# A change to a kernel

A Trainium2 kernel in raw Bass. Each change is traced through the code before it is run; then its result is given, and at the end why.

## The inputs

The reference program's inputs, by name, type and shape:

~~~text
x: float32 [128, 64, 128]
adj: int32 [128, 64, 64]
L0_gnn_W: float32 [128, 128]
L0_gnn_a: float32 [1, 256]
L0_ffn_Wq_pk: float32 [128, 1024]
L0_ffn_pk_keys: float32 [2, 128, 8, 64]
L0_ffn_Wq: float32 [128, 1024]
L0_ffn_keys_table: float32 [131072, 128]
L0_ffn_values_table: float32 [131072, 128]
L0_ffn_Wo: float32 [1024, 128]
L1_gnn_W_msg: float32 [128, 128]
L1_gnn_W_upd: float32 [128, 128]
L1_gnn_bias: float32 [128]
L1_ffn_attention_mask: float32 [8, 1, 1, 2048]
L1_ffn_wr: float32 [128, 1]
L1_ffn_br: float32 [1]
L1_ffn_w1: float32 [128, 512]
L1_ffn_b1: float32 [512]
L1_ffn_w2: float32 [512, 128]
L1_ffn_b2: float32 [128]
~~~

## The kernel

This version passes the check below. Parts that the changes do not touch are left out, as marked.

~~~python
from contextlib import ExitStack
import numpy as np
import concourse.bass as bass
from concourse import mybir
ALU = mybir.AluOpType
ACT = mybir.ActivationFunctionType
AX = mybir.AxisListType
F32 = mybir.dt.float32
U32 = mybir.dt.uint32
U8 = mybir.dt.uint8
I32 = mybir.dt.int32
P = 128
G = 64
D = 128
H = 8
TOPK = 16
NKEY = 128
DK = 64
HID = 512
HC = HID // P
KEPT = 31
SLOTS = 4
ROW_GROUPS = ((0, 5), (5, 11), (11, TOPK))
NG = len(ROW_GROUPS)
SIDE_HEAD = H - 1
SIDE = 4
SIDE_GROUPS = ((SIDE, 8), (8, 12), (12, TOPK))
ROW_BYTES = 2 * D * 4
SP_FETCHES = [(j, q, q + 32) for j in range(2) for q in range(0, P, 32)] + [(3, 0, 32), (3, 32, 64)]
ACT_FETCHES = ([(2, q, q + 12) for q in range(0, 120, 12)] + [(2, 120, P)]
               + [(3, q, q + 12) for q in range(64, 124, 12)] + [(3, 124, P)])
SP_ROWS = sum(q1 - q0 for _, q0, q1 in SP_FETCHES)
ACT_ROWS = sum(q1 - q0 for _, q0, q1 in ACT_FETCHES)
assert SP_ROWS + ACT_ROWS == SIDE * P
TURNS = H * NG
HALF = HC // 2
QUAD = 4
EPS = 1e-5
NEG_EDGE = -1.0e9
NEG_CAUSAL = -1.0e30
NEG_TAKEN = -3.0e38
GELU_C = 1.5957691216057308
GELU_A = 0.044715
BLOCKS = ((0, 1, 0, 8), (1, 1, 0, 4), (2, 2, 0, 2), (4, 4, 0, 1),
          (0, 1, 8, 8), (1, 1, 4, 4), (2, 2, 2, 3), (4, 4, 1, 2), (8, 8, 0, 1))
CAND = sum(ni * nj for _, ni, _, nj in BLOCKS)
NEAR = sum(ni * nj for _, ni, _, nj in BLOCKS[:4])
PLACE = 2.0 ** 15
class Tile:
    def __init__(self, i, p):
        self.i, self.p, self.n = i, p, i * 2 + p
    def next(self):
        return Tile(self.i, 1) if self.p == 0 else Tile(self.i + 1, 0)
    def prev(self):
        return Tile(self.i, 0) if self.p == 1 else Tile(self.i - 1, 1)
class Steps:
    def __init__(self, eng, sem):
        self.eng, self.sem, self.count = eng, sem, 0
    def mark(self, ins):
        self.count += 1
        ins.then_inc(self.sem, 1)
    def settle(self):
        self.eng.wait_ge(self.sem, self.count)
    def then(self, ins):
        self.mark(ins)
        self.settle()
    def restart(self):
        self.settle()
        self.eng.sem_clear(self.sem)
        self.count = 0
def pool_groups(h):
    return SIDE_GROUPS if h == SIDE_HEAD else ROW_GROUPS
def build(nc, x, adj, gat_wT, gat_a, wq_pk, keysT, wq, table, wo, w_msg, w_upd, bias, wr, br, w1, b1, w2, b2, out):
    TILES = x.shape[0] // P
    ctx = ExitStack()
    with ctx:
        def sb(name, shape, dt=F32):
            return ctx.enter_context(nc.sbuf_tensor(name, shape, dt))
        def bank(name):
            return ctx.enter_context(nc.psum_tensor(name, [P, 4, P], F32))
        def sem(name):
            return ctx.enter_context(nc.semaphore(name))
        def sems(name, n):
            return [sem(f"{name}{i}") for i in range(n)]
        ident = sb("ident", [P, P])
        ident_g = sb("ident_g", [P, G])
        before_g = sb("before_g", [P, G])
        before = sb("before", [P, P])
# ... lines 89 to 116 left out
        qT = sb("qT", [P, 2, H, P])
        row_idx = sb("row_idx", [P, 2, H, TOPK], U32)
        row_w = sb("row_w", [P, 2, H, TOPK])
        out_sb = sb("out_sb", [P, 2, D])
        ln_stats = sb("ln_stats", [P, 4, 6])
        ln_mv = sb("ln_mv", [P, 4, 2])
        ln_ve = sb("ln_ve", [P, 4])
        ln_log = sb("ln_log", [P, 4])
        ln_r0 = sb("ln_r0", [P, 4])
        ln_c = sb("ln_c", [P, 4])
        ln_r = sb("ln_r", [P, 4])
        xn = sb("xn", [P, 4, D])
        xnT = sb("xnT", [P, 4, P])
        gh_sb = sb("gh_sb", [P, D])
        ghT_sb = sb("ghT_sb", [P, P])
        no_edge = sb("no_edge", [P, G], I32)
        edge_raw = sb("edge_raw", [P, G])
        edge = sb("edge", [P, G])
        gat_negmax = sb("gat_negmax", [P, 1])
        gat_sum = sb("gat_sum", [P, 1])
        gat_rsum = sb("gat_rsum", [P, 1])
        gat_p = sb("gat_p", [P, P])
        gat_pT_sb = sb("gat_pT_sb", [P, P])
        qpT = sb("qpT", [P, H, P])
        best = sb("best", [P, 2 * QUAD, 2, TOPK])
        best_u = sb("best_u", [P, QUAD, 2, TOPK], U32)
        left = sb("left", [P, 4, NKEY])
        pair_left = sb("pair_left", [P, QUAD, CAND])
        top_s = sb("top_s", [P, QUAD, TOPK])
        top_u = sb("top_u", [P, QUAD, TOPK], U32)
        top_place = sb("top_place", [P, QUAD, TOPK])
        apart = sb("apart", [P, QUAD, TOPK // 2, CAND])
        row_f = sb("row_f", [P, QUAD, TOPK])
        top_d = sb("top_d", [P, QUAD, TOPK])
        top_e = sb("top_e", [P, QUAD, TOPK])
        top_sum = sb("top_sum", [P, QUAD])
        top_rsum = sb("top_rsum", [P, QUAD])
        rows = sb("rows", [P, SLOTS, TOPK, 2 * D])
        side = sb("side", [P, SIDE, 2 * D])
        side_f = sb("side_f", [P, SIDE])
        side_at = sb("side_at", [SIDE, 2, P], U32)
        table_bytes = table.bitcast(U8).flatten()
        diag = sb("diag", [P, 2, TOPK, P])
        kT_sb = sb("kT_sb", [P, 2, P])
        kv_sb = sb("kv_sb", [P, 4, 2 * D])
        at_sm = sb("at_sm", [P, 2, P])
        at_negmax = sb("at_negmax", [P, 2])
        at_sum = sb("at_sum", [P, 2])
        at_rsum = sb("at_rsum", [P, 2])
        at_p = sb("at_p", [P, 2, P])
        at_pn = sb("at_pn", [P, 2, P])
        at_pT_sb = sb("at_pT_sb", [P, 2, P])
        at_oT_sb = sb("at_oT_sb", [P, H, P])
        x2 = sb("x2", [P, D])
        x3 = sb("x3", [P, D])
        mh_sb = sb("mh_sb", [P, D + 1])
        deg_c = sb("deg_c", [P, 3])
        upd_b = sb("upd_b", [P, D])
        node_sum = sb("node_sum", [P, D])
        wts = sb("wts", [P, G])
        wts_tmp = sb("wts_tmp", [P, G])
        own_w = sb("own_w", [P, 1])
        rank_gt = sb("rank_gt", [P, 1])
        rank_eq = sb("rank_eq", [P, 1])
        rank = sb("rank", [P, 1])
        scale_w = sb("scale_w", [P, 1])
        hid = sb("hid", [P, HC, P])
        hid_q = sb("hid_q", [P, HC, P])
        hid_a = sb("hid_a", [P, HC, P])
        hid_e = sb("hid_e", [P, HC, P])
        hid_g = sb("hid_g", [P, HC, P])
        y_sb = sb("y_sb", [P, D])
        ps_kv = [bank(f"ps_kv{i}") for i in range(2)]
        ps_sim = [bank(f"ps_sim{i}") for i in range(2)]
        ps_at = bank("ps_at")
        ps_c = bank("ps_c")
        ps_hid = bank("ps_hid")
        ps_pair = ctx.enter_context(nc.psum_tensor("ps_pair", [P, 2 * QUAD, G], F32))
        gat_consts_loaded = sem("gat_consts_loaded")
        consts_loaded = sem("consts_loaded")
        consts_made = sem("consts_made")
        consts_spread = sem("consts_spread")
        x_loaded = sems("x_loaded", 2)
        adj_loaded = sems("adj_loaded", 2)
        inputs_used = sem("inputs_used")
        stored = sems("stored", 2)
        var_ready = sems("var_ready", 4)
        rstd_ready = sems("rstd_ready", 4)
        xn_ready = sems("xn_ready", 4)
        xnT_psum = sems("xnT_psum", 4)
        xnT_ready = sems("xnT_ready", 4)
        gat_h = sem("gat_h")
        gat_h_sb = sem("gat_h_sb")
        gat_e = sem("gat_e")
        gat_e_sb = sem("gat_e_sb")
        gat_max = sem("gat_max")
        gat_exp = sem("gat_exp")
        gat_pT = sem("gat_pT")
        gat_pT_done = sem("gat_pT_done")
        gat_o = sem("gat_o")
        q_psum = sem("q_psum")
        q_copied = sem("q_copied")
        sim_ready = sem("sim_ready")
        sim_used = sem("sim_used")
        top_ready = sem("top_ready")
        top_exp = sem("top_exp")
        choice_ready = sem("choice_ready")
        rows_landed = [sems(f"rows_landed{h}_", NG) for h in range(H)]
        side_cols = sem("side_cols")
        side_psum = sem("side_psum")
        side_ready = sem("side_ready")
        sp_landed = sem("sp_landed")
        act_landed = sem("act_landed")
        side_done = sem("side_done")
        side_go = sem("side_go")
        pool_go = sem("pool_go")
        diag_ready = sem("diag_ready")
        kv_done = sem("kv_done")
        kv_copied = sem("kv_copied")
        at_kT = sem("at_kT")
        at_kT_done = sem("at_kT_done")
        at_s = sem("at_s")
        at_max = sem("at_max")
        at_exp = sem("at_exp")
        at_norm = sem("at_norm")
        at_pT = sem("at_pT")
        at_pT_done = sem("at_pT_done")
        at_oT = sem("at_oT")
        at_oT_done = sem("at_oT_done")
        mem_out = sem("mem_out")
        msg_h = sem("msg_h")
        msg_h_sb = sem("msg_h_sb")
        msg_sum = sem("msg_sum")
        ffn_in = sem("ffn_in")
        hid_ready = sem("hid_ready")
        hid_square = sem("hid_square")
        gelu_arg = sem("gelu_arg")
        gelu_exp = sem("gelu_exp")
        gelu_ready = sem("gelu_ready")
        ffn_out = sem("ffn_out")
        out_ready = sem("out_ready")
        vec_steps = sem("vec_steps")
        vec_go = sem("vec_go")
        act_steps = sem("act_steps")
        GAT_CONSTS = [(a_cols[:, :], gat_a), (gat_w_sb[:, :], gat_wT)]
        CONSTS = [
            (wq_pk_sb[:, :], wq_pk), (keys_sb[0:DK, :, 0, :], keysT[0:DK]), (keys_sb[DK:P, :, 1, :], keysT[DK:P]),
            (wq_sb[:, :], wq), (wo_sb[:, :, :], wo.rearrange("(h d) n -> d h n", d=D)),
            (w_msg_sb[:, :], w_msg), (w_upd_sb[:, :], w_upd), (bias_sb[:, :], bias.partition_broadcast(P)),
            (wr_col[:, :], wr), (br_sb[:, :], br.partition_broadcast(P)), (w1_sb[:, :], w1),
            (b1_sb[:, :], b1), (w2_sb[:, :, :], w2.rearrange("(c p) n -> p c n", p=P)),
            (b2_sb[:, :], b2.partition_broadcast(P)),
        ]
        MEMSETS = 10
        POOL_CONSTS = MEMSETS + 3
        SPREAD = 10
        T_NORM0, T_PROJECT, T_EDGES, T_SOFTMAX, T_MIX, T_NORM1, T_QUERIES = 1, 2, 3, 4, 5, 6, 7
        T_WO, T_NORM2, T_MESSAGES, T_SUMS, T_NORM3, T_HIDDEN, T_OUT = 4, 9, 10, 11, 12, 13, 15
        T_SIMS = (8, 9, 11, 13)
        T_MORE_QUERIES = (20, 21)
        T_KEYS = (8, 10, 12, 14)
        T_PAIRS = (12, 16)
        T_SIDE = 20
        T_FETCHES = (0, 1, 2, 4, 5, 6, 7, 8, 9, 10, 11, 12, 15, 16, 17, 18, 19)
        def pair_at(prev, t, turn):
            k = turn // 6 - 1
            return (t, k, turn % 6) if k >= 0 else (prev, H // 2 - 1, turn % 6)
        block = ctx.enter_context(nc.Block())
        def addresses(kind, t, j, q0, q1):
            _, picks = nc.values_load_multi_w_load_instructions(
                side_at[j:j + 1, t.p, q0:q1], engines=(kind,), min_val=0, max_val=(H * NKEY * NKEY - 1) * ROW_BYTES,
                skip_runtime_bounds_check_because="it is made of two keys' numbers and a head's")
            return picks
        def fetch(queue, j, q, at):
            return queue.dma_start(side[q:q + 1, j, :].bitcast(U8), table_bytes[bass.ds(at, ROW_BYTES)].unsqueeze(0))
        @block.sync
        def _(sp):
            def load(t):
                sp.dma_start(x_in[:, t.p, :], x[bass.ds(t.n * P, P), :]).then_inc(x_loaded[t.p], 16)
                sp.dma_start(adj_in[:, t.p, :], adj[bass.ds(t.n * P, P), :]).then_inc(adj_loaded[t.p], 16)
            def side_rows(t):
                sp.wait_ge(side_ready, t.n + 1)
                sp.wait_ge(side_done, t.n + 1)
                sp.sem_inc(side_go, 1)
                for j, q0, q1 in SP_FETCHES:
                    picks = addresses(mybir.EngineType.SP, t, j, q0, q1)
                    for q in range(q0, q1):
                        fetch(sp, j, q, picks[q - q0]).then_inc(sp_landed, 16)
            def load_after(t):
                sp.wait_ge(inputs_used, t.n + 1)
                load(Tile(t.i + 1, t.p))
            def store(t):
                sp.wait_ge(out_ready, t.n + 1)
                sp.dma_start(out[bass.ds(t.n * P, P), :], out_sb[:, t.p, :]).then_inc(stored[t.p], 16)
            sp.sem_inc(stored[0], 16)
            sp.sem_inc(stored[1], 16)
            load(Tile(0, 0))
            for dst, src in GAT_CONSTS:
                sp.dma_start(dst, src).then_inc(gat_consts_loaded, 16)
            sp.wait_ge(consts_made, 1)
            for dst, src in CONSTS:
                sp.dma_start(dst, src).then_inc(consts_loaded, 16)
            load(Tile(0, 1))
            load_after(Tile(0, 0))
            side_rows(Tile(0, 0))
            load_after(Tile(0, 1))
            side_rows(Tile(0, 1))
            with sp.Fori(0, TILES // 2 - 2) as i:
                load_after(Tile(i + 1, 0))
                store(Tile(i, 0))
                side_rows(Tile(i + 1, 0))
                load_after(Tile(i + 1, 1))
                store(Tile(i, 1))
                side_rows(Tile(i + 1, 1))
            for p in range(2):
                store(Tile(TILES // 2 - 2, p))
                side_rows(Tile(TILES // 2 - 1, p))
            for p in range(2):
                store(Tile(TILES // 2 - 1, p))
            for p in range(2):
                sp.wait_ge(stored[p], 16 * (TILES // 2 + 1))
        @block.gpsimd
        def _(pool):
            pool.memset(keys_sb[:, :, :, :], 0.0).then_inc(consts_made, 1)
            pool.memset(ident[:, :], 0.0).then_inc(consts_made, 1)
            pool.memset(causal[:, :], 0.0).then_inc(consts_made, 1)
            pool.memset(before[:, :], 1.0).then_inc(consts_made, 1)
            pool.memset(neg_edge[:, :], NEG_EDGE).then_inc(consts_made, 1)
            pool.memset(adj_f[:, :, :], 0.0).then_inc(consts_made, 1)
            pool.memset(gat_p[:, :], 0.0).then_inc(consts_made, 1)
            pool.memset(mh_sb[:, D:D + 1], 1.0).then_inc(consts_made, 1)
            pool.iota(place_i[:, :], [[1, CAND]], base=0, channel_multiplier=0).then_inc(consts_made, 1)
            pool.iota(head_i[:, :], [[1, H]], base=0, channel_multiplier=0).then_inc(consts_made, 1)
            pool.wait_ge(consts_made, MEMSETS)
            pool.affine_select(out=ident[:, :], in_=ident[:, :], compare_op=ALU.not_equal, fill=1.0, base=0,
                               pattern=[[-1, P]], channel_multiplier=1).then_inc(consts_made, 1)
            pool.affine_select(out=before[:, :], in_=before[:, :], compare_op=ALU.is_gt, fill=0.0, base=0,
                               pattern=[[-1, P]], channel_multiplier=1).then_inc(consts_made, 1)
            pool.affine_select(out=causal[:, :], in_=causal[:, :], compare_op=ALU.is_ge, fill=NEG_CAUSAL, base=0,
                               pattern=[[-1, P]], channel_multiplier=1).then_inc(consts_made, 1)
            def gathers(t):
                for h in range(H):
                    slot = h % SLOTS
                    if h % QUAD == 0:
                        pool.wait_ge(choice_ready, t.n * 2 + h // QUAD + 1)
                    pool.wait_ge(kv_done, t.n * H + h + 1)
                    pool.sem_inc(pool_go, 1)
                    for group, (j0, j1) in enumerate(pool_groups(h)):
                        for j in range(j0, j1):
                            pool.indirect_dma_start(
                                out=rows[:, slot, j, :], out_offset=None, in_=table,
                                in_offset=bass.IndirectOffsetOnAxis(ap=row_idx[:, t.p, h, j:j + 1], axis=0),
                            ).then_inc(rows_landed[h][group], 16)
            with pool.Fori(0, TILES // 2) as i:
                gathers(Tile(i, 0))
                gathers(Tile(i, 1))
        @block.vector
        def _(dve):
            own = Steps(dve, vec_steps)
            mark, then, settle = own.mark, own.then, own.settle
            V = nc.vector
            def norm_stats(t, j, src):
                then(V.bn_stats(ln_stats[:, j, :], src))
                then(V.bn_aggr(ln_mv[:, j, :], ln_stats[:, j, :]))
                V.tensor_scalar(ln_ve[:, j:j + 1], ln_mv[:, j, 1:2], EPS, None, ALU.add).then_inc(var_ready[j], 1)
            def norm_apply(t, j, src):
                ve, r0, c, r = (b[:, j:j + 1] for b in (ln_ve, ln_r0, ln_c, ln_r))
                dve.wait_ge(rstd_ready[j], t.n + 1)
                then(V.scalar_tensor_tensor(c, r0, r0, ve, ALU.mult, ALU.mult))
                then(V.tensor_scalar(c, c, -0.5, 1.5, ALU.mult, ALU.add))
                then(V.tensor_tensor(r, r0, c, ALU.mult))
                V.tensor_scalar(xn[:, j, :], src, ln_mv[:, j, 0:1], r, ALU.subtract, ALU.mult).then_inc(xn_ready[j], 1)
            def scores_max(t, k):
                dve.wait_ge(at_s, t.n * 4 + k + 1)
                then(V.tensor_tensor(at_sm[:, :, :], ps_at[:, 2:4, :],
                                     causal[:, :].unsqueeze(1).to_broadcast([P, 2, P]), ALU.add))
                V.tensor_reduce(at_negmax[:, :], at_sm[:, :, :], AX.X, ALU.max, negate=True).then_inc(at_max, 1)
            def scores_norm(t, k):
                dve.wait_ge(at_exp, t.n * 4 + k + 1)
                then(V.reciprocal(at_rsum[:, :], at_sum[:, :]))
                V.tensor_tensor(at_pn[:, :, :], at_p[:, :, :],
                                at_rsum[:, :].unsqueeze(2).to_broadcast([P, 2, P]), ALU.mult).then_inc(at_norm, 1)
            def f_norm0(t):
                dve.wait_ge(x_loaded[t.p], (t.i + 1) * 16)
                norm_stats(t, 0, x_in[:, t.p, :])
                norm_apply(t, 0, x_in[:, t.p, :])
            def f_edges(t):
                dve.wait_ge(adj_loaded[t.p], (t.i + 1) * 16)
                mark(V.tensor_scalar(no_edge[:, :], adj_in[:, t.p, :], 0.0, None, ALU.is_equal))
                dve.wait_ge(gat_e_sb, t.n + 1)
                then(V.scalar_tensor_tensor(edge[:, :], edge_raw[:, :], 0.2, edge_raw[:, :], ALU.mult, ALU.max))
                then(V.copy_predicated(edge[:, :], no_edge[:, :], neg_edge[:, :]))
                V.tensor_reduce(gat_negmax[:, :], edge[:, :], AX.X, ALU.max, negate=True).then_inc(gat_max, 1)
            def f_sum(t):
                dve.wait_ge(gat_exp, t.n + 1)
                mark(V.reciprocal(gat_rsum[:, :], gat_sum[:, :]))
            def f_residual(t):
                dve.wait_ge(gat_o, t.n + 1)
                settle()
                then(V.scalar_tensor_tensor(x1[:, t.p, :], ps_c[:, 1, :], gat_rsum[:, :], x_in[:, t.p, :],
                                            ALU.mult, ALU.add))
                norm_stats(t, 1, x1[:, t.p, :])
                norm_apply(t, 1, x1[:, t.p, :])
            def f_adjacency(t):
                for g in range(2):
                    r = slice(g * G, (g + 1) * G)
                    mark(V.tensor_copy(adj_f[r, t.p, r], adj_in[r, t.p, :]))
                settle()
                dve.sem_inc(inputs_used, 1)
            def keys_first(t, q):
                dve.wait_ge(sim_ready, t.n * 4 + q + 1)
                dve.sem_inc(vec_go, 1)
                for c in range(4):
                    e, side = 2 * (q % 2) + c % 2, c // 2
                    mark(V.max(best[:, e, side, 0:8], ps_sim[q % 2][:, c, :]))
                settle()
                for c in range(4):
                    e, side = 2 * (q % 2) + c % 2, c // 2
                    mark(V.match_replace(left[:, c, :], best[:, e, side, 0:8], ps_sim[q % 2][:, c, :], NEG_TAKEN))
            def keys_rest(t, q):
                for c in range(4):
                    e, side = 2 * (q % 2) + c % 2, c // 2
                    ins = V.max_index(best_u[:, e, side, 0:8], best[:, e, side, 0:8], ps_sim[q % 2][:, c, :])
                    if c < 3:
                        mark(ins)
# ... lines 442 to 444 left out
                for c in range(4):
                    e, side = 2 * (q % 2) + c % 2, c // 2
                    mark(V.max(best[:, e, side, 8:16], left[:, c, :]))
                settle()
                for c in range(4):
                    e, side = 2 * (q % 2) + c % 2, c // 2
                    mark(V.max_index(best_u[:, e, side, 8:16], best[:, e, side, 8:16], left[:, c, :]))
            def pair_scores(t, d):
                settle()
                dve.wait_ge(sim_used, t.n * 4 + 2 * d + 2)
                mark(V.tensor_copy(best[:, QUAD:2 * QUAD, 0, :], best_u[:, :, 0, :]))
                then(V.tensor_scalar(best[:, QUAD:2 * QUAD, 1, :], best_u[:, :, 1, :], float(NKEY), None, ALU.mult))
                at = 0
                for i0, ni, j0, nj in BLOCKS:
                    a = best[:, :, 0, i0:i0 + ni].unsqueeze(3).to_broadcast([P, 2 * QUAD, ni, nj])
                    b = best[:, :, 1, j0:j0 + nj].unsqueeze(2).to_broadcast([P, 2 * QUAD, ni, nj])
                    o = ps_pair[:, :, at:at + ni * nj].rearrange("p e (i j) -> p e i j", i=ni)
                    mark(V.tensor_tensor(o, a, b, ALU.add))
                    at += ni * nj
                settle()
                mark(V.tensor_tensor(ps_pair[:, QUAD:2 * QUAD, 0:CAND], ps_pair[:, QUAD:2 * QUAD, 0:CAND],
                                     place[:, :].unsqueeze(1).to_broadcast([P, QUAD, CAND]), ALU.add))
            def pairs_first(t, d):
                for e in range(QUAD):
                    mark(V.max(top_s[:, e, 0:8], ps_pair[:, e, 0:CAND]))
                settle()
                for e in range(QUAD):
                    mark(V.match_replace(pair_left[:, e, :], top_s[:, e, 0:8], ps_pair[:, e, 0:CAND], NEG_TAKEN))
                for e in range(QUAD):
                    mark(V.max_index(top_u[:, e, 0:8], top_s[:, e, 0:8], ps_pair[:, e, 0:CAND]))
                settle()
            def pairs_rest(t, d):
                for e in range(QUAD):
                    mark(V.max(top_s[:, e, 8:16], pair_left[:, e, :]))
                settle()
                for e in range(QUAD):
                    mark(V.max_index(top_u[:, e, 8:16], top_s[:, e, 8:16], pair_left[:, e, :]))
                V.tensor_tensor(top_d[:, :, :], top_s[:, :, :], top_s[:, :, 0:1].to_broadcast([P, QUAD, TOPK]),
                                ALU.subtract).then_inc(top_ready, 1)
                settle()
                then(V.tensor_scalar(top_place[:, :, :], top_u[:, :, :], PLACE, None, ALU.mult))
            def pair_rows(t, d, half):
                ks = slice(half * 8, half * 8 + 8)
                n = (NEAR, CAND)[half]
                settle()
                then(V.tensor_tensor(
                    apart[:, :, :, 0:n], ps_pair[:, QUAD:2 * QUAD, 0:n].unsqueeze(2).to_broadcast([P, QUAD, 8, n]),
                    top_place[:, :, ks].unsqueeze(3).to_broadcast([P, QUAD, 8, n]), ALU.subtract))
                mark(V.tensor_reduce(row_f[:, :, ks], apart[:, :, :, 0:n], AX.X, ALU.min, apply_absolute_value=True))
            def pair_weights(t, d):
                hs = slice(QUAD * d, QUAD * (d + 1))
                settle()
                mark(V.tensor_tensor(row_idx[:, t.p, hs, :], row_f[:, :, :],
                                     head_row[:, hs].unsqueeze(2).to_broadcast([P, QUAD, TOPK]), ALU.add))
                if SIDE_HEAD // QUAD == d:
                    V.tensor_scalar(side_f[:, :], row_f[:, SIDE_HEAD % QUAD, 0:SIDE],
                                    float(SIDE_HEAD * NKEY * NKEY), None, ALU.add).then_inc(side_cols, 1)
                dve.wait_ge(top_exp, t.n * 2 + d + 1)
                then(V.tensor_reduce(top_sum[:, :], top_e[:, :, :], AX.X, ALU.add))
                then(V.reciprocal(top_rsum[:, :], top_sum[:, :]))
                V.tensor_tensor(row_w[:, t.p, hs, :], top_e[:, :, :],
                                top_rsum[:, :].unsqueeze(2).to_broadcast([P, QUAD, TOPK]),
                                ALU.mult).then_inc(choice_ready, 1)
            def side_addresses(t):
                dve.wait_ge(side_psum, t.n + 1)
                V.tensor_scalar(side_at[:, t.p, :], ps_hid[0:SIDE, 0, :], float(ROW_BYTES), None,
                                ALU.mult).then_inc(side_ready, 1)
            def t_residual(t):
                dve.wait_ge(mem_out, t.n + 1)
                then(V.tensor_tensor(x2[:, :], ps_hid[:, 0, :], x1[:, t.p, :], ALU.add))
                norm_stats(t, 2, x2[:, :])
                norm_apply(t, 2, x2[:, :])
# ... lines 517 to 530 left out
            def t_hidden(t):
                dve.wait_ge(ffn_in, t.n + 1)
                for half in range(2):
                    cs = slice(half * HALF, (half + 1) * HALF)
                    V.tensor_tensor(hid[:, cs, :], ps_hid[:, cs, :],
                                    b1_sb[:, cs].unsqueeze(2).to_broadcast([P, HALF, P]), ALU.add).then_inc(hid_ready, 1)
                for g in range(2):
                    r = slice(g * G, (g + 1) * G)
                    mark(V.tensor_scalar(wts[r, :], ps_c[r, 1, r], br_sb[r, :], None, ALU.add))
# ... lines 540 to 554 left out
            def t_gelu(t):
                for half in range(2):
                    cs = slice(half * HALF, (half + 1) * HALF)
                    dve.wait_ge(gelu_exp, t.n * 2 + half + 1)
                    then(V.reciprocal(hid_e[:, cs, :], hid_e[:, cs, :]))
                    V.tensor_tensor(hid_g[:, cs, :], hid[:, cs, :], hid_e[:, cs, :], ALU.mult).then_inc(gelu_ready, 1)
            def t_out(t):
                dve.wait_ge(ffn_out, t.n + 1)
                then(V.tensor_tensor(y_sb[:, :], ps_c[:, 2, :], b2_sb[:, :], ALU.add))
                then(V.scalar_tensor_tensor(y_sb[:, :], y_sb[:, :], scale_w[:, :], xn[:, 3, :], ALU.mult, ALU.add))
                dve.wait_ge(stored[t.p], (t.i + 1) * 16)
                V.tensor_tensor(out_sb[:, t.p, :], y_sb[:, :], x3[:, :], ALU.add).then_inc(out_ready, 1)
# ... lines 567 to 622 left out
            def end(t):
                scores_max(t, H // 2 - 1)
                scores_norm(t, H // 2 - 1)
                t_residual(t)
                t_sums(t)
                t_hidden(t)
                t_gelu_arg(t)
                t_gelu(t)
                t_out(t)
# ... lines 632 to 643 left out
            begin(first)
            step(None, first, first.next())
            with dve.Fori(0, TILES // 2 - 1) as i:
                step(Tile(i, 0), Tile(i, 1), Tile(i + 1, 0))
                step(Tile(i, 1), Tile(i + 1, 0), Tile(i + 1, 1))
            step(last.prev(), last, None)
            end(last)
        @block.scalar
        def _(act):
            own = Steps(act, act_steps)
            A = nc.scalar
            def rstd(t, j):
                act.wait_ge(var_ready[j], t.n + 1)
                own.then(A.activation(ln_log[:, j:j + 1], ln_ve[:, j:j + 1], ACT.Ln))
                A.activation(ln_r0[:, j:j + 1], ln_log[:, j:j + 1], ACT.Exp, scale=-0.5).then_inc(rstd_ready[j], 1)
            def copy_xnT(t, j):
                act.wait_ge(xnT_psum[j], t.n + 1)
                A.copy(xnT[:, j, :], ps_c[:, 0, :]).then_inc(xnT_ready[j], 1)
            def diagonals(t, h, group, between=None):
                j0, j1 = ROW_GROUPS[group]
                q = q1 = 0
                if between:
                    tf, n = between
                    if n == 0:
                        act.wait_ge(side_ready, tf.n + 1)
                        act.wait_ge(side_done, tf.n + 1)
                        act.sem_inc(side_go, 1)
                    jf, q, q1 = ACT_FETCHES[n]
                    q0, picks = q, addresses(mybir.EngineType.Activation, tf, jf, q, q1)
                if group == 0 and h % QUAD == 0:
                    act.wait_ge(choice_ready, t.n * 2 + h // QUAD + 1)
                for j in range(j0, j1):
                    ins = A.activation(diag[:, h % 2, j, :], ident[:, :], ACT.Copy, scale=row_w[:, t.p, h, j:j + 1])
                    if j1 == TOPK and j == j1 - 1:
                        ins.then_inc(diag_ready, 1)
                    upto = q1 if j == j1 - 1 else min(q1, q + 2)
                    for q in range(q, upto):
                        fetch(act, jf, q, picks[q - q0]).then_inc(act_landed, 16)
                    q = upto
            def copy_kv(t, h):
                act.wait_ge(kv_done, t.n * H + h + 1 + SLOTS)
                A.copy(kv_sb[:, h % 4, :], ps_kv[h % 2][:, 0:2, :].rearrange("p a b -> p (a b)")).then_inc(kv_copied, 1)
            def copy_kT(t, k):
                act.wait_ge(at_kT, t.n * 4 + k + 1)
                A.copy(kT_sb[:, :, :], ps_at[:, 0:2, :]).then_inc(at_kT_done, 1)
            def scores_exp(t, k):
                act.wait_ge(at_max, t.n * 4 + k + 1)
                for b in range(2):
                    ins = A.activation(at_p[:, b, :], at_sm[:, b, :], ACT.Exp, bias=at_negmax[:, b:b + 1],
                                       accum_out=at_sum[:, b:b + 1])
                ins.then_inc(at_exp, 1)
            def copy_pT(t, k):
                act.wait_ge(at_pT, t.n * 4 + k + 1)
                A.copy(at_pT_sb[:, :, :], ps_at[:, 0:2, :]).then_inc(at_pT_done, 1)
            def copy_oT(t, k):
                act.wait_ge(at_oT, t.n * 4 + k + 1)
                A.copy(at_oT_sb[:, 2 * k:2 * k + 2, :], ps_at[:, 2:4, :]).then_inc(at_oT_done, 1)
            def f_copies(t):
                act.wait_ge(gat_h, t.n + 1)
                own.mark(A.copy(ghT_sb[:, :], ps_c[:, 2, :]))
                A.copy(gh_sb[:, :], ps_c[:, 1, :]).then_inc(gat_h_sb, 1)
            def f_edges(t):
                act.wait_ge(gat_e, t.n + 1)
                for g in range(2):
                    r = slice(g * G, (g + 1) * G)
                    ins = A.copy(edge_raw[r, :], ps_c[r, 3, r])
                ins.then_inc(gat_e_sb, 1)
                act.wait_ge(gat_max, t.n + 1)
                for g in range(2):
                    r = slice(g * G, (g + 1) * G)
                    ins = A.activation(gat_p[r, r], edge[r, :], ACT.Exp, bias=gat_negmax[r, :],
                                       accum_out=gat_sum[r, :])
                ins.then_inc(gat_exp, 1)
            def f_softmax(t):
                act.wait_ge(gat_pT, t.n + 1)
                A.copy(gat_pT_sb[:, :], ps_c[:, 0, :]).then_inc(gat_pT_done, 1)
            def f_queries(t, part, u):
                act.wait_ge(q_psum, t.n * 4 + part + 1)
                if part < 2:
                    dst, s = qpT[:, 4 * part:4 * part + 4, :], 1.0
                else:
                    dst, s = qT[:, t.p, 4 * (part - 2):4 * (part - 2) + 4, :], float(D) ** -0.5
                A.mul(dst, ps_sim[part % 2][:, :, :], s).then_inc(q_copied, 1)
            def top_exps(t, d):
                act.wait_ge(top_ready, t.n * 2 + d + 1)
                A.activation(top_e[:, :, :], top_d[:, :, :], ACT.Exp).then_inc(top_exp, 1)
            def t_messages(t):
                act.wait_ge(msg_h, t.n + 1)
                A.copy(mh_sb[:, 0:D], ps_c[:, 1, :]).then_inc(msg_h_sb, 1)
            def t_square(t, half):
                act.wait_ge(hid_ready, t.n * 2 + half + 1)
                cs = slice(half * HALF, (half + 1) * HALF)
                own.then(A.activation(hid_q[:, cs, :], hid[:, cs, :], ACT.Square))
                A.activation(hid_q[:, cs, :], hid_q[:, cs, :], ACT.Copy, bias=1.0, scale=GELU_A).then_inc(hid_square, 1)
            def t_exp(t, half):
                act.wait_ge(gelu_arg, t.n * 2 + half + 1)
                cs = slice(half * HALF, (half + 1) * HALF)
                own.then(A.activation(hid_e[:, cs, :], hid_a[:, cs, :], ACT.Exp))
                A.activation(hid_e[:, cs, :], hid_e[:, cs, :], ACT.Copy, bias=1.0).then_inc(gelu_exp, 1)
            def step(prev, t, nxt):
                for turn in range(TURNS):
                    h, group = divmod(turn, NG)
                    if h + 1 < H:
                        diagonals(t, h + 1, group, (t, T_FETCHES.index(turn)) if turn in T_FETCHES else None)
                    elif nxt:
                        diagonals(nxt, 0, group)
# ... lines 750 to 809 left out
                rstd(t, 2)
                copy_xnT(t, 2)
                t_messages(t)
                rstd(t, 3)
                copy_xnT(t, 3)
                t_square(t, 0)
                t_square(t, 1)
                t_exp(t, 0)
                t_exp(t, 1)
            A.preload_act_table_set("natural_log_exp_and_others")
            act.wait_ge(consts_made, POOL_CONSTS)
            first, last = Tile(0, 0), Tile(TILES // 2 - 1, 1)
            begin(first)
            step(None, first, first.next())
            with act.Fori(0, TILES // 2 - 1) as i:
                step(Tile(i, 0), Tile(i, 1), Tile(i + 1, 0))
                step(Tile(i, 1), Tile(i + 1, 0), Tile(i + 1, 1))
            step(last.prev(), last, None)
            end(last)
        @block.tensor
        def _(pe):
            T = nc.tensor
            def mm(out, lhsT, rhs, start=True, stop=True):
                return T.matmul(out, lhsT, rhs, start=start, stop=stop)
            def turn_xn(t, j):
                pe.wait_ge(xn_ready[j], t.n + 1)
                T.transpose(ps_c[:, 0, :], xn[:, j, :], ident[:, :]).then_inc(xnT_psum[j], 1)
            def weigh(t, h, group):
                slot, b = h % SLOTS, h % 2
                j0, j1 = pool_groups(h)[group]
                first, last = pool_groups(h)[0][0], TOPK - 1
                if group == 0:
                    pe.wait_ge(diag_ready, t.n * H + h + 1)
                    pe.wait_ge(kv_copied, t.n * H + h + 1)
                pe.wait_ge(rows_landed[h][group], (t.n + 1) * (16 * (j1 - j0)))
                acc = ps_kv[b][:, 0:2, :].rearrange("p a b -> p (a b)")
                if j1 == TOPK and h == SIDE_HEAD:
                    pe.wait_ge(sp_landed, (t.n + 1) * (16 * SP_ROWS))
                    pe.wait_ge(act_landed, (t.n + 1) * (16 * ACT_ROWS))
                    for j in range(SIDE):
                        ins = mm(acc, diag[:, b, j, :], side[:, j, :], start=False, stop=False)
                    ins.then_inc(side_done, 1)
                for j in range(j0, j1):
                    ins = mm(acc, diag[:, b, j, :], rows[:, slot, j, :], start=j == first, stop=j == last)
                if j1 == TOPK:
                    ins.then_inc(kv_done, 1)
            def turn_k(t, k, first=False):
                pe.wait_ge(kv_copied, t.n * H + 2 * k + 2 + 2)
                if not first:
                    pe.wait_ge(at_oT_done, t.n * 4 + k)
                for b in range(2):
                    ins = T.transpose(ps_at[:, b, :], kv_sb[:, (2 * k + b) % 4, 0:D], ident[:, :])
                ins.then_inc(at_kT, 1)
            def scores(t, k):
                pe.wait_ge(q_copied, t.n * 4 + 4)
                pe.wait_ge(at_kT_done, t.n * 4 + k + 1)
                for b in range(2):
                    ins = mm(ps_at[:, 2 + b, :], qT[:, t.p, 2 * k + b, :], kT_sb[:, b, :])
                ins.then_inc(at_s, 1)
            def turn_p(t, k):
                pe.wait_ge(at_norm, t.n * 4 + k + 1)
                for b in range(2):
                    ins = T.transpose(ps_at[:, b, :], at_pn[:, b, :], ident[:, :])
                ins.then_inc(at_pT, 1)
            def attend(t, k):
                pe.wait_ge(at_pT_done, t.n * 4 + k + 1)
                for b in range(2):
                    ins = mm(ps_at[:, 2 + b, :], kv_sb[:, (2 * k + b) % 4, D:2 * D], at_pT_sb[:, b, :])
                ins.then_inc(at_oT, 1)
            def f_project(t):
                pe.wait_ge(xnT_ready[0], t.n + 1)
                mm(ps_c[:, 1, :], xnT[:, 0, :], gat_w_sb[:, :])
                mm(ps_c[:, 2, :], gat_w_sb[:, :], xnT[:, 0, :]).then_inc(gat_h, 1)
            def f_edges(t):
                pe.wait_ge(gat_h_sb, t.n + 1)
                mm(ps_c[:, 3, :], ghT_sb[:, :], a_left[:, :], stop=False)
                mm(ps_c[:, 3, :], a_right[:, :], ghT_sb[:, :], start=False).then_inc(gat_e, 1)
            def f_softmax(t):
                pe.wait_ge(gat_exp, t.n + 1)
                T.transpose(ps_c[:, 0, :], gat_p[:, :], ident[:, :]).then_inc(gat_pT, 1)
            def f_mix(t):
                pe.wait_ge(gat_pT_done, t.n + 1)
                mm(ps_c[:, 1, :], gat_pT_sb[:, :], gh_sb[:, :]).then_inc(gat_o, 1)
            def f_queries(t, part, first=False):
                if part < 2:
                    pe.wait_ge(xnT_ready[1], t.n + 1)
                    if not first:
                        pe.wait_ge(q_copied, t.n * 4 - 1 + part)
                else:
                    pe.wait_ge(sim_used, t.n * 4 + part + 1)
                w = wq_pk_sb if part < 2 else wq_sb
                for c in range(4):
                    n = 4 * (part % 2) + c
                    ins = mm(ps_sim[part % 2][:, c, :], w[:, n * P:(n + 1) * P], xnT[:, 1, :])
                ins.then_inc(q_psum, 1)
            def similarities(t, q):
                if q < 2:
                    pe.wait_ge(q_copied, t.n * 4 + 2)
                else:
                    pe.wait_ge(sim_used, t.n * 4 + q - 1)
                for side in range(2):
                    chunk = 4 * side + q
                    ins = mm(ps_sim[q % 2][:, 2 * side:2 * side + 2, :].rearrange("p a b -> p (a b)"),
                             qpT[:, chunk, :], keys_sb[:, chunk, :, :].rearrange("p a b -> p (a b)"))
                ins.then_inc(sim_ready, 1)
            def turn_side(t):
                pe.wait_ge(side_cols, t.n + 1)
                T.transpose(ps_hid[0:SIDE, 0, :], side_f[:, :], ident[:, :]).then_inc(side_psum, 1)
            def t_wo(t, behind):
                pe.wait_ge(at_oT_done, t.n * 4 + 4)
                pe.wait_ge(side_ready, t.n + 1 + behind)
                for h in range(H):
                    ins = mm(ps_hid[:, 0, :], at_oT_sb[:, h, :], wo_sb[:, h, :], start=h == 0, stop=h == H - 1)
                ins.then_inc(mem_out, 1)
            def t_messages(t):
                pe.wait_ge(xnT_ready[2], t.n + 1)
                mm(ps_c[:, 2, :], xnT[:, 2, :], w_upd_sb[:, :])
                mm(ps_c[:, 1, :], xnT[:, 2, :], w_msg_sb[:, :]).then_inc(msg_h, 1)
            def t_sums(t):
                pe.wait_ge(msg_h_sb, t.n + 1)
                mm(ps_c[:, 3, :], adj_f[:, t.p, :], mh_sb[:, 0:D])
                mm(ps_c[:, 0, 0:1], adj_f[:, t.p, :], mh_sb[:, D:D + 1]).then_inc(msg_sum, 1)
            def t_hidden(t):
                pe.wait_ge(xnT_ready[3], t.n + 1)
                mm(ps_c[:, 1, :], wr_sb[:, :], xnT[:, 3, :])
                for c in range(HC):
                    ins = mm(ps_hid[:, c, :], w1_sb[:, c * P:(c + 1) * P], xnT[:, 3, :])
                ins.then_inc(ffn_in, 1)
            def t_out(t):
                for c in range(HC):
                    if c % HALF == 0:
                        pe.wait_ge(gelu_ready, t.n * 2 + c // HALF + 1)
                    ins = mm(ps_c[:, 2, :], hid_g[:, c, :], w2_sb[:, c, :], start=c == 0, stop=c == HC - 1)
                ins.then_inc(ffn_out, 1)
            def step(prev, t, nxt):
# ... lines 945 to 970 left out
                        if turn == T_OUT: t_out(prev)
                    if nxt:
                        for part in (2, 3):
                            if turn == T_MORE_QUERIES[part - 2]: f_queries(nxt, part)
                        for q in range(4):
                            if turn == T_SIMS[q]: similarities(nxt, q)
                        if turn == T_SIDE: turn_side(nxt)
            def begin(t):
                turn_xn(t, 0)
                f_project(t)
                f_edges(t)
                f_softmax(t)
                f_mix(t)
                turn_xn(t, 1)
                pe.wait_ge(consts_loaded, 16 * len(CONSTS))
                f_queries(t, 0, first=True)
                f_queries(t, 1, first=True)
                for q in range(4):
                    similarities(t, q)
                f_queries(t, 2)
                f_queries(t, 3)
                pe.wait_ge(consts_spread, SPREAD)
                turn_side(t)
            def end(t):
                turn_k(t, H // 2 - 1)
                scores(t, H // 2 - 1)
                turn_p(t, H // 2 - 1)
                attend(t, H // 2 - 1)
                t_wo(t, 0)
                turn_xn(t, 2)
                t_messages(t)
                t_sums(t)
                turn_xn(t, 3)
                t_hidden(t)
                t_out(t)
            pe.sem_inc(kv_done, SLOTS)
            pe.sem_inc(kv_copied, 2)
            pe.sem_inc(side_done, 1)
            pe.wait_ge(consts_made, POOL_CONSTS)
            pe.wait_ge(gat_consts_loaded, 16 * len(GAT_CONSTS))
            pe.wait_ge(consts_spread, 2)
            first, last = Tile(0, 0), Tile(TILES // 2 - 1, 1)
            begin(first)
            step(None, first, first.next())
            with pe.Fori(0, TILES // 2 - 1) as i:
                step(Tile(i, 0), Tile(i, 1), Tile(i + 1, 0))
                step(Tile(i, 1), Tile(i + 1, 0), Tile(i + 1, 1))
            step(last.prev(), last, None)
            end(last)
def layout(x, adj, L0_gnn_W, L0_gnn_a, L0_ffn_Wq_pk, L0_ffn_pk_keys, L0_ffn_Wq, L0_ffn_keys_table,
           L0_ffn_values_table, L0_ffn_Wo, L1_gnn_W_msg, L1_gnn_W_upd, L1_gnn_bias, L1_ffn_wr, L1_ffn_br,
           L1_ffn_w1, L1_ffn_b1, L1_ffn_w2, L1_ffn_b2):
    c = np.ascontiguousarray
    keys = np.asarray(L0_ffn_pk_keys)
    keys = keys.transpose(2, 3, 0, 1).reshape(4, 2, DK, 2, NKEY)
    keys = keys.transpose(1, 2, 3, 0, 4).reshape(P, H, NKEY)
    return {
        "x": c(np.asarray(x).reshape(-1, D)), "adj": c(np.asarray(adj).reshape(-1, G)),
        "gat_wT": c(np.asarray(L0_gnn_W).T), "gat_a": c(np.asarray(L0_gnn_a).reshape(2, D).T),
        "wq_pk": c(L0_ffn_Wq_pk), "keysT": c(keys), "wq": c(L0_ffn_Wq),
        "table": np.concatenate([np.asarray(L0_ffn_keys_table), np.asarray(L0_ffn_values_table)], axis=1),
        "wo": c(L0_ffn_Wo), "w_msg": c(L1_gnn_W_msg), "w_upd": c(L1_gnn_W_upd), "bias": c(L1_gnn_bias),
        "wr": c(L1_ffn_wr), "br": c(L1_ffn_br), "w1": c(L1_ffn_w1),
        "b1": c(np.asarray(L1_ffn_b1).reshape(HC, P).T), "w2": c(L1_ffn_w2), "b2": c(L1_ffn_b2),
    }
def kernel(**inputs):
    import concourse.bacc as _bacc
    from concourse.bass_utils import run_bass_kernel_spmd as _run
    inputs = dict(inputs)
    inputs.pop("L1_ffn_attention_mask")
    shape = inputs["x"].shape
    nc = _bacc.Bacc("TRN2", target_bir_lowering=False, num_devices=1)
    arrays = {f"in_{k}_dram": a for k, a in layout(**inputs).items()}
    args = [nc.dram_tensor(k, a.shape, mybir.dt.from_np(a.dtype), kind="ExternalInput").ap()
            for k, a in arrays.items()]
    out = nc.dram_tensor("out_dram", (shape[0] * shape[1], shape[2]), F32, kind="ExternalOutput").ap()
    build(nc, *args, out)
    r = _run(nc, [arrays], core_ids=[0])
    return r.results[0]["out_dram"].reshape(shape)
~~~

## The check

Each version is built for the chip and then run in the instruction-level simulator with its race detector on. The run must end, and the outputs must be finite and agree with the reference within bounds. A version can fail by a data race, a semaphore race, a deadlock, NaN or inf, wrong values, a read of memory that it has not written, or a refusal by the build. The simulator fills memory that was never written with NaN and refuses most reads of bytes that still belong to an earlier tile.

## Change 1, to the kernel above

~~~diff
--- before.py
+++ after.py
@@ -23,12 +23,13 @@
 ROW_GROUPS = ((0, 5), (5, 11), (11, TOPK))
 NG = len(ROW_GROUPS)
 SIDE_HEAD = H - 1
-SIDE = 4
-SIDE_GROUPS = ((SIDE, 8), (8, 12), (12, TOPK))
+SIDE = 5
+SIDE_GROUPS = ((SIDE, 9), (9, 13), (13, TOPK))
 ROW_BYTES = 2 * D * 4
-SP_FETCHES = [(j, q, q + 32) for j in range(2) for q in range(0, P, 32)] + [(3, 0, 32), (3, 32, 64)]
-ACT_FETCHES = ([(2, q, q + 12) for q in range(0, 120, 12)] + [(2, 120, P)]
-               + [(3, q, q + 12) for q in range(64, 124, 12)] + [(3, 124, P)])
+SP_FETCHES = ([(j, q, q + 32) for j in (0, 1) for q in range(0, P, 32)]
+              + [(4, 0, 32), (4, 32, 64), (4, 64, 96), (4, 96, 112)])
+ACT_FETCHES = ([(j, q, q + 16) for j in (2, 3) for q in (0, 16)]
+               + [(j, q, q + 12) for j in (2, 3) for q in range(32, P, 12)] + [(4, 112, P)])
 SP_ROWS = sum(q1 - q0 for _, q0, q1 in SP_FETCHES)
 ACT_ROWS = sum(q1 - q0 for _, q0, q1 in ACT_FETCHES)
 assert SP_ROWS + ACT_ROWS == SIDE * P
@@ -152,7 +153,7 @@
         top_sum = sb("top_sum", [P, QUAD])
         top_rsum = sb("top_rsum", [P, QUAD])
         rows = sb("rows", [P, SLOTS, TOPK, 2 * D])
-        side = sb("side", [P, SIDE, 2 * D])
+        side = sb("side", [P, 2, SIDE, 2 * D])
         side_f = sb("side_f", [P, SIDE])
         side_at = sb("side_at", [SIDE, 2, P], U32)
         table_bytes = table.bitcast(U8).flatten()
@@ -225,8 +226,8 @@
         side_cols = sem("side_cols")
         side_psum = sem("side_psum")
         side_ready = sem("side_ready")
-        sp_landed = sem("sp_landed")
-        act_landed = sem("act_landed")
+        sp_landed = sems("sp_landed", 2)
+        act_landed = sems("act_landed", 2)
         side_done = sem("side_done")
         side_go = sem("side_go")
         pool_go = sem("pool_go")
@@ -277,7 +278,7 @@
         T_KEYS = (8, 10, 12, 14)
         T_PAIRS = (12, 16)
         T_SIDE = 20
-        T_FETCHES = (0, 1, 2, 4, 5, 6, 7, 8, 9, 10, 11, 12, 15, 16, 17, 18, 19)
+        T_FETCHES = tuple(range(21))
         def pair_at(prev, t, turn):
             k = turn // 6 - 1
             return (t, k, turn % 6) if k >= 0 else (prev, H // 2 - 1, turn % 6)
@@ -287,8 +288,8 @@
                 side_at[j:j + 1, t.p, q0:q1], engines=(kind,), min_val=0, max_val=(H * NKEY * NKEY - 1) * ROW_BYTES,
                 skip_runtime_bounds_check_because="it is made of two keys' numbers and a head's")
             return picks
-        def fetch(queue, j, q, at):
-            return queue.dma_start(side[q:q + 1, j, :].bitcast(U8), table_bytes[bass.ds(at, ROW_BYTES)].unsqueeze(0))
+        def fetch(queue, t, j, q, at):
+            return queue.dma_start(side[q:q + 1, t.p, j, :].bitcast(U8), table_bytes[bass.ds(at, ROW_BYTES)].unsqueeze(0))
         @block.sync
         def _(sp):
             def load(t):
@@ -301,7 +302,7 @@
                 for j, q0, q1 in SP_FETCHES:
                     picks = addresses(mybir.EngineType.SP, t, j, q0, q1)
                     for q in range(q0, q1):
-                        fetch(sp, j, q, picks[q - q0]).then_inc(sp_landed, 16)
+                        fetch(sp, t, j, q, picks[q - q0]).then_inc(sp_landed[t.p], 16)
             def load_after(t):
                 sp.wait_ge(inputs_used, t.n + 1)
                 load(Tile(t.i + 1, t.p))
@@ -678,7 +679,7 @@
                         ins.then_inc(diag_ready, 1)
                     upto = q1 if j == j1 - 1 else min(q1, q + 2)
                     for q in range(q, upto):
-                        fetch(act, jf, q, picks[q - q0]).then_inc(act_landed, 16)
+                        fetch(act, tf, jf, q, picks[q - q0]).then_inc(act_landed[tf.p], 16)
                     q = upto
             def copy_kv(t, h):
                 act.wait_ge(kv_done, t.n * H + h + 1 + SLOTS)
@@ -844,10 +845,10 @@
                 pe.wait_ge(rows_landed[h][group], (t.n + 1) * (16 * (j1 - j0)))
                 acc = ps_kv[b][:, 0:2, :].rearrange("p a b -> p (a b)")
                 if j1 == TOPK and h == SIDE_HEAD:
-                    pe.wait_ge(sp_landed, (t.n + 1) * (16 * SP_ROWS))
-                    pe.wait_ge(act_landed, (t.n + 1) * (16 * ACT_ROWS))
+                    pe.wait_ge(sp_landed[t.p], (t.i + 1) * (16 * SP_ROWS))
+                    pe.wait_ge(act_landed[t.p], (t.i + 1) * (16 * ACT_ROWS))
                     for j in range(SIDE):
-                        ins = mm(acc, diag[:, b, j, :], side[:, j, :], start=False, stop=False)
+                        ins = mm(acc, diag[:, b, j, :], side[:, t.p, j, :], start=False, stop=False)
                     ins.then_inc(side_done, 1)
                 for j in range(j0, j1):
                     ins = mm(acc, diag[:, b, j, :], rows[:, slot, j, :], start=j == first, stop=j == last)
@@ -1005,7 +1006,7 @@
                 t_out(t)
             pe.sem_inc(kv_done, SLOTS)
             pe.sem_inc(kv_copied, 2)
-            pe.sem_inc(side_done, 1)
+            pe.sem_inc(side_done, 2)
             pe.wait_ge(consts_made, POOL_CONSTS)
             pe.wait_ge(gat_consts_loaded, 16 * len(GAT_CONSTS))
             pe.wait_ge(consts_spread, 2)
~~~

### Trace

**Step 1. The diff, in order.**
- Constants: `SIDE` goes 4 to 5, and `SIDE_GROUPS` becomes (5,9), (9,13), (13,16). `SP_FETCHES` and `ACT_FETCHES` are redrawn.
- `side` gains a parity axis: `[P, 2, SIDE, 2 * D]`. `side_f` and `side_at` widen through `SIDE`.
- `sp_landed` and `act_landed` become pairs, one per tile parity.
- `T_FETCHES` becomes turns 0 to 20.
- `fetch` takes the tile and writes `side[q:q+1, t.p, j, :]`. Both callers pass it and increment the parity's semaphore.
- `weigh` waits on the parity's semaphores with `(t.i + 1)` and reads `side[:, t.p, j, :]`.
- The opening `side_done` credit goes 1 to 2.

**Step 2. Do the fetch lists cover every row once?** SP takes j=0 and j=1 in full, which is 256, plus j=4 for 0..112, giving 368. ACT takes j=2 and j=3 as 0..16 and 16..32, then starts 32, 44, 56, 68, 80, 92, 104, 116; the last piece ends at 128. That is 256 rows, plus (4,112,128) for 16, giving 272. The sum is 640 = 5*128, so the assert holds and no row of `side` stays unwritten.

**Step 3. Is every ACT entry issued?** There are 4 + 16 + 1 = 21 entries, and `T_FETCHES` has 21 turns, so `index(turn)` runs 0..20. The branch needs `h + 1 < H`. Turn 20 has h=6 and group 2, so it is the last turn that takes it; turns 21..23 go to `nxt`. Every entry is issued once per tile, in the last tile too.

**Step 4. Does the drip loop drain 16 rows?** Groups have 5, 6 and 5 members. In a group of 5, four members issue 2 each (8 rows), and the last takes `upto = q1`, another 8. In a group of 6, five issue 10 and the last 6. With 12 rows, a group of 6 issues 10 and then 2. With `between=None`, q = q1 = 0 and nothing is issued. The counts hold.

**Step 5. Register demand.** `addresses` on ACT now returns up to 16 values where it returned 12. SP already takes 32 per call through the same function. The Trainium skill does not give a register count, so this leaves a small doubt about ACT, whose wait expressions live beside the picks. Nothing printed puts 16 above what SP holds.

**Step 6. Rows the Pool fetches for head 7.** `gathers` and `weigh` both use `pool_groups(h)`. Per tile the groups land 4, 4 and 3 gathers, so 64, 64 and 48. The PE waits for `(t.n+1)*(16*(j1-j0))`, the same numbers. `first` is `SIDE` = 5, so `start=True` falls on j=5 in group 0, before the side matmuls of group 2, which have `start=False`. j=15 stops the sum. All of 0..15 is added once. The ACT diagonals still write all 16 columns by `ROW_GROUPS`, and `diag_ready` comes after j=15, before group 0 of `weigh`.

**Step 7. The fifth column.** `side_f` takes `row_f[:, 3, 0:5]`. The transpose writes `ps_hid[0:5, 0, :]`, and DVE reads those five partitions into `side_at`, shape `[5, 2, P]`. Operands start at partition 0, one input is PSUM, and the output is 4-byte SBUF. Values reach 131071*1024, a 17-bit integer times a power of two, exact in fp32. SP and ACT read partition 4 as `side_at[4:5, ...]`. The writes exist before `side_ready`.

**Step 8. Can a fetch overwrite `side` before the PE has read it?** The credit is 2, and tile n's side matmuls bring `side_done` to n+3. A fetch for tile n waits for n+1. Tile 0 needs 1 and tile 1 needs 2, both from the credit, into untouched halves. Tile 2 needs 3, which is tile 0's matmuls, the last readers of half 0. Tile 7 needs 8, reached by tile 5. The increment is on the fifth side matmul, and the skill's TensorE page says matmuls complete in program order, so the earlier four are done. ACT waits only at n == 0, but turn 0 precedes its other fetches in its own stream. The WAR is closed.

**Step 9. Can one landing wait be met by another tile's increments?** Tile n+1's fetches may now fly beside tile n's. A single semaphore would let them fill each other's count, the hazard that the skill's DMA page describes for two DMAs in flight sharing one semaphore. Here they are on different parities. On parity 0, tile 0 waits for 5888 and 4352, and tile 2 for twice that. Tile 2's fetches start only after `side_done` 3, which follows tile 0's wait. In the loop, `t.i` counts earlier tiles of the parity; the last tile has i = TILES/2-1 and waits for TILES/2 batches. The counts are exact.

**Step 10. `side_at` was already two-deep; did the old credit protect it?** The suspicion is that DVE rewrites `side_at[:, p]` for tile n+1 while a queue still reads tile n-1's addresses. DVE waits for `side_psum` n+2, from `turn_side(nxt)` at PE turn 20 of tile n. The body of the PE's `step` is partly left out, but its `turn_side` line is printed. By then the PE has passed tile n-1's group 2 of head 7, where it waited for every landing of tile n-1. A landing implies that its address was read. SP and ACT are both covered.

**Step 11. Is there a cycle?** SP waits for `store(n-2)`, then `side_ready` n+1 and `side_done` n+1. The last is now looser by one tile. The PE needs tile n's landings only in head 7's last group. ACT's last fetch sits in turn 20, issued after the diagonal that raises `diag_ready` for head 7, and adds no wait. The new fetch turns 3, 13 and 14 add address loads and DMAs but no semaphore wait. No new wait edge appears. `side_go` is incremented, and no printed line waits on it.

**Step 12. Space.** `side` goes from 4 KiB to 10 KiB per partition. Printed tensors come to about 151 KiB: `rows` 64, `diag` 16, the five `hid` buffers 10, `side` 10, `qT` 8, `apart` 6.75, and so on. The constants in the left-out lines have sizes suggested by their uses: `keys_sb` 8, `wq_pk_sb`, `wq_sb` and `wo_sb` 4 each, `w1` and `w2` 2 each, and small ones, about 35 KiB. Near 186 KiB against roughly 208 KiB usable, this is not close. PSUM is unchanged. Two more semaphores keep the total below the 256 on the core, of which some are reserved.

**Step 13. Weighing.** No fault was found. The riskiest new access is the fetch into `side[:, t.p]` while the previous tile's rows are pending. It is closed by `wait_ge(side_done, t.n + 1)` with a credit of 2, together with the per-parity landing semaphores. What remains is ACT's register use and the partly left-out `step` bodies. The forecast is that the version passes.

Verdict before the run: it passes the check (chance of passing: 86 in 100).

### Result

The version passed the check. It also gave the right result on a Trainium2 chip.

## Why change 1 passed

A near version failed with a semaphore race:

~~~text
SemaphoreRace: PE (I-14133) waits for semaphore $174 sp_landed >= 5888, which can be met by SP (I-146) (incremented it to 16), SP (I-147) (incremented it to 32), SP (I-148) (incremented it to 48), SP (I-149) (incremented it to 64), SP (I-150) (incremented it to 80), SP (I-151) (incremented it to 96), SP (I-152) (incremented it to 112), SP (I-153) (incremented it to 128), SP (I-154) (incremented it to 144), SP (I-155) (incremented it to 160), SP (I-156) (incremented it to 176), SP (I-157) (incremented it to 192), SP (I-158) (incremented it to 208), SP (I-159) (incremented it to 224), SP (I-160) (incremented it to 240), SP (I-161) (incremented it to 256), SP (I-162) (incremented it to 272), SP [cut]
~~~

From that version to this one:

~~~diff
--- before.py
+++ after.py
@@ -227,6 +227,6 @@
         side_psum = sem("side_psum")
         side_ready = sem("side_ready")
-        sp_landed = sem("sp_landed")
-        act_landed = sem("act_landed")
+        sp_landed = sems("sp_landed", 2)
+        act_landed = sems("act_landed", 2)
         side_done = sem("side_done")
         side_go = sem("side_go")
@@ -303,5 +303,5 @@
                     picks = addresses(mybir.EngineType.SP, t, j, q0, q1)
                     for q in range(q0, q1):
-                        fetch(sp, t, j, q, picks[q - q0]).then_inc(sp_landed, 16)
+                        fetch(sp, t, j, q, picks[q - q0]).then_inc(sp_landed[t.p], 16)
             def load_after(t):
                 sp.wait_ge(inputs_used, t.n + 1)
@@ -680,5 +680,5 @@
                     upto = q1 if j == j1 - 1 else min(q1, q + 2)
                     for q in range(q, upto):
-                        fetch(act, tf, jf, q, picks[q - q0]).then_inc(act_landed, 16)
+                        fetch(act, tf, jf, q, picks[q - q0]).then_inc(act_landed[tf.p], 16)
                     q = upto
             def copy_kv(t, h):
@@ -846,6 +846,6 @@
                 acc = ps_kv[b][:, 0:2, :].rearrange("p a b -> p (a b)")
                 if j1 == TOPK and h == SIDE_HEAD:
-                    pe.wait_ge(sp_landed, (t.n + 1) * (16 * SP_ROWS))
-                    pe.wait_ge(act_landed, (t.n + 1) * (16 * ACT_ROWS))
+                    pe.wait_ge(sp_landed[t.p], (t.i + 1) * (16 * SP_ROWS))
+                    pe.wait_ge(act_landed[t.p], (t.i + 1) * (16 * ACT_ROWS))
                     for j in range(SIDE):
                         ins = mm(acc, diag[:, b, j, :], side[:, t.p, j, :], start=False, stop=False)
~~~

The riskiest point is the opening credit `pe.sem_inc(side_done, 2)`. It lets SP's fetches for tile n+1 start before the PE has met its landing wait for tile n. The bytes are safe because `side[q:q + 1, t.p, j, :]` alternates halves, and `wait_ge(side_done, t.n + 1)` holds tile n+2 until tile n's side matmuls have run.

The count needs its own protection. `.then_inc(sp_landed[t.p], 16)` with `wait_ge(sp_landed[t.p], (t.i + 1) * (16 * SP_ROWS))` counts one parity only. Its next user, tile n+2, starts after tile n's wait has passed. `act_landed` is split alike.

The near version differs in exactly these lines: one `sp_landed` and one `act_landed` for all tiles. Its message names the PE waiting for `sp_landed >= 5888`, which is 16 * 368, tile 0's wait. Tile 1's 368 SP fetches wait for `side_done` 2, which the credit gives, and for `side_ready` 2, which follows the PE's `turn_side` at turn 20 of tile 0, before head 7's last group, so they could add to the same count while tile 0's rows were still in flight. The list of increments is cut, so that tile 1's are among them is likely, not shown.

The rule that a wait must not be met by different increments comes from the message. The Trainium skill's DMA page gives the chip-side reason: a second DMA's early engine completions can fill the first one's count. The near version on a chip: not run.

The trace in hindsight. The forecast was right. Step 9 decided it, with the credit arithmetic of step 8; together they close the real risk.

Step 11 is false in "The new fetch turns 3, 13 and 14": the old `T_FETCHES` had 17 turns and lacked 20 too, so four turns are new. Turn 20 likewise adds no wait.

Step 12 is false in "Printed tensors come to about 151 KiB": the printed `sb` calls sum to 157356 bytes, about 153.7 KiB. The margin stays wide.

The result settles the register doubt of step 5 and the space estimate for the left-out constants. Steps 10 and 11 rest partly on left-out `step` bodies, and step 12's constants partly on a guess.

To carry over. When a change lets the next tile's DMAs start before the current tile's landing wait has passed, check that the buffer is split per slot in flight, that the landing semaphores are too unless those DMAs start after the current tile's have landed, and that reuse of each slot waits for its consumer.
